# A change to a kernel

A Trainium2 kernel in raw Bass. Each change is traced through the code before it is run; then its result is given, and at the end why.

## The inputs

From the reference program:

~~~python
kernel_name = 'mk_gps_d1_gnn_r8_9b73bc'
~~~

The reference program's inputs, by name, type and shape:

~~~text
x: float32 [1250, 512]
src: int32 [21250]
dst: int32 [21250]
L0_gnn_gate_W: float32 [512, 4]
L0_gnn_gate_b: float32 [4]
L0_gnn_Wl: float32 [4, 2, 512, 512]
L0_gnn_bl: float32 [4, 2, 512]
L0_gnn_Wr: float32 [4, 2, 512, 512]
L0_mix_w_qkv: float32 [512, 1536]
L0_mix_w_out: float32 [512, 512]
L0_mix_b_out: float32 [512]
L0_ffn_gate_w: float32 [16, 512]
L0_ffn_expert_bias: float32 [16]
L0_ffn_shared_gate_up: float32 [1024, 512]
L0_ffn_shared_down: float32 [512, 512]
L0_ffn_expert_gate_up: float32 [16, 1024, 512]
L0_ffn_expert_down: float32 [16, 512, 512]
~~~

## The kernel

This version passes the check below. Parts that the changes do not touch are left out, as marked.

~~~python
import math
from contextlib import ExitStack
import concourse.bass as bass
from concourse import mybir
from concourse.alu_op_type import AluOpType as ALU
F32, F32R, BF16 = mybir.dt.float32, mybir.dt.float32r, mybir.dt.bfloat16
I16, I32, U32 = mybir.dt.int16, mybir.dt.int32, mybir.dt.uint32
ACT = mybir.ActivationFunctionType
AX = mybir.AxisListType
P = 128
N, D, E = 1250, 512, 21250
NT = math.ceil(N / P)
NP = NT * P
LAST = N - (NT - 1) * P
KD = D // P
CHUNKS = [(0, 428), (428, 426), (854, 426)]
EPS = 1e-5
CW = CHUNKS[0][1]
STEPS1 = len(CHUNKS) * 2 * KD
RING = 4
GRING = 3
# ... lines 22 to 38 left out
NE, TOPK, FF = 16, 3, 512
GU = 2 * FF
ROUTED = (TOPK * N + NE * P) // P
TILES = NT + ROUTED
ROW = 528
# ... lines 44 to 50 stand in the diff
    ctx = ExitStack()
    base = (nc.sbuf_base + 63) // 64 * 64
# ... lines 53 to 55 left out
    place = [0]
# ... lines 57 to 64 left out
    ident = here("ident", [P, P], F32)
    ones_row = here("ones_row", [1, P], F32)
    valid = here("valid", [P, NT], F32)
# ... lines 68 to 77 left out
    place[0] = X0 = (place[0] + 255) // 256 * 256
    X = here("X", [P, NT, D], F32)
    XN = here("XN", [P, NT, D], F32)
    XT = here("XT", [P, KD, NP], F32)
# ... lines 82 to 111 left out
    place[0] = R0
# ... lines 113 to 122 left out
    place[0] = R0
# ... lines 124 to 127 left out
    W = at("W", [P, 2, 2, KD, D], F32, place[0])
    WR = here("WR", [P, 2, 2, KD, D], F32R)
# ... lines 130 to 134 left out
    graw = [here(f"graw{i}", [P, CW], F32) for i in range(GRING)]
    slabs0 = place[0]
    place[0] = conv0
    slabs = [None, None] + [[here(f"slab{s}{i}", [P, n], F32R) for s, n in SLAB] for i in (2, 3)]
    assert place[0] <= slabs0 - GRING * CW * 4 and slabs0 + 2 * (2 * D + 2 * CW) * 4 <= nc.sbuf_usable_end - base
    place[0] = slabs0
    slabs[0:2] = [[here(f"slab{s}{i}", [P, n], F32R) for s, n in SLAB] for i in (0, 1)]
    place[0] = slabs0
    hs = [[here(f"hs{s}{i}", [P, KD, P], F32R) for s in "HL"] for i in range(2)]
    place[0] = slabs0
    g_out = [here(f"g_out{i}", [P, KD, P], F32) for i in range(2)]
    place[0] = X0 + NT * D * 4
    GUW = [here(f"GUW{s}", [P, 2, KD, GU], F32R) for s in "HL"]
    DNW = [here(f"DNW{s}", [P, 2, KD, D], F32R) for s in "HL"]
    raw = here("raw", [P, WB, D], F32)
    xg = here("xg", [P, ROW], F32)
    xt = [here(f"xt{s}", [P, KD, P], F32R) for s in "HL"]
    ht = [here(f"ht{s}", [P, KD, P], F32R) for s in "HL"]
    sig = here("sig", [P, FF], F32)
    ug = here("ug", [P, FF], F32)
    hid = here("hid", [P, FF], F32)
# ... lines 156 to 161 left out
    nt_i = here("nt_i", [P, NE + 1], I32)
    F0 = place[0]
    XR = here("XR", [P, NT, ROW], F32)
    xft = [here(f"xft{i}", [P, KD, P], F32) for i in range(2)]
    fg_raw = here("fg_raw", [NE, D], F32)
    fgT = here("fgT", [P, KD, NE], F32)
    fb = here("fb", [P, NE], F32)
    aff = here("aff", [P, NT, NE], F32)
    score = here("score", [P, NT, NE], F32)
    f8 = here("f8", [P, NT, 8], F32)
    f8i = here("f8i", [P, NT, 8], U32)
    f8f = here("f8f", [P, NT, 8], F32)
    io16 = here("io16", [P, NE], F32)
    pick = here("pick", [P, TOPK, NT, NE], F32)
    M = here("M", [P, NT + 1, NE], F32)
    pref = here("pref", [P, NT, NE], F32)
    tmp16 = here("tmp16", [P, NT, NE], F32)
    gsel = here("gsel", [P, TOPK, NT], F32)
    gsum = here("gsum", [P, 2, NT], F32)
    sl = here("sl", [P, TOPK, NT], F32)
    sl_u = here("sl_u", [P, TOPK, NT], U32)
    cnt = here("cnt", [P, 6, NE], F32)
    cnt_i = here("cnt_i", [P, NE], I32)
    upper = here("upper", [P, P], F32)
    ones2 = here("ones2", [P, P], F32)
    B = [ctx.enter_context(nc.psum_tensor(f"B{i}", [P, 512], F32)) for i in range(8)]
    gt = nc.dram_tensor("gt", [KD, P, NP], F32, kind="Internal").ap()
    slots = nc.dram_tensor("slots", [(TILES + 1) * P, ROW], F32, kind="Internal").ap()
    def sem(name):
        return ctx.enter_context(nc.semaphore(name))
    ready = {n: sem(n) for n in (
# ... lines 193 to 205 left out
        "t_chain", "xg_read", "f_nt", "waited",
    )}
    gt_out = [sem(f"gt_out{i}") for i in range(2)]
    g_in = [sem(f"g_in{i}") for i in range(GRING)]
    raw_in = [sem(f"raw_in{i}") for i in range(WB // RB)]
    S = ready
    block = ctx.enter_context(nc.Block())
    def cols(n):
        return slice(n * P, (n + 1) * P)
    def wait_first(eng, name, value):
        eng.wait_ge(S[name], value)
# ... lines 217 to 231 stand in the diff
                with eng.Fori(1, n):
                    tile(e, False)
        n = eng.value_load(nt_i[0:1, NE:NE + 1], min_val=1, max_val=NT)
        with eng.Fori(0, n):
            tile(None, False)
    @block.sync
    def _(sp):
        sp.wait_ge(S["x_in"], 1)
        sp.dma_start(X[:, 0:NT - 1, :], x[0:(NT - 1) * P, :].rearrange("(t p) d -> p t d", p=P)).then_inc(S["x_in"], 16)
        sp.dma_start(X[0:LAST, NT - 1, :], x[(NT - 1) * P:N, :]).then_inc(S["x_in"], 16)
# ... lines 242 to 259 left out
        def first_weights(e, half):
            for m, t in enumerate((wl, wr)):
                sp.dma_start(W[:, bass.ds(half, 1), m].rearrange("p o k n -> p (o k) n"),
                             t[bass.ds(e, 1), 0].rearrange("o (k p) n -> p (o k) n", p=P)).then_inc(S["w1_in"], 16)
        def second_weights(t, e, half, name):
            sp.dma_start(W[:, bass.ds(half, 1), 1].rearrange("p o k n -> p (o k) n"),
                         t[bass.ds(e, 1), 1].rearrange("o (k p) n -> p (o k) n", p=P)).then_inc(S[name], 16)
        sp.wait_ge(S["o_pe"], NT)
        first_weights(0, 0)
        for i in range(NT):
            sp.wait_ge(S["ag_done"], i + 1)
            sp.dma_start(gt[:, :, cols(i)].rearrange("k p n -> p k n"), g_out[i % 2][:, :, :]).then_inc(gt_out[i % 2], 16)
        for t in gt_out:
            sp.wait_ge(t, 16 * NT // 2)
        def expert_loads(e, last):
            half = e & 1
            for n in range(KD * len(CHUNKS)):
                (c, w), k = CHUNKS[n // KD], n % KD
                if n == GRING:
# ... lines 279 to 285 stand in the diff
            second_weights(wr, e, half, "wr2_in")
            if not last:
                wait_first(sp, "g_pe", e * NT + (NT + 2))
                first_weights(e + 1, (e + 1) & 1)
        with sp.Fori(0, GE - 1) as e:
            expert_loads(e, False)
# ... lines 292 to 302 stand in the diff
        sp.wait_ge(S["f_consts"], 1)
        sp.dma_start(slots[0:NP, :].rearrange("(t p) c -> p t c", p=P), XR[:, :, :]).then_inc(S["f_shared"], 16)
        def raw_blocks(e, r):
            w = ex_gu[bass.ds(e, 1), r * RB * P:(r + 1) * RB * P, :] if r < 2 else ex_dn[bass.ds(e, 1)]
            sp.dma_start(raw[:, r * RB:(r + 1) * RB, :], w.rearrange("o (q p) d -> p (o q) d", p=P)).then_inc(raw_in[r], 16)
        sp.wait_ge(S["f_shared"], 16)
        sp.dma_start(xg[:, :], slots[0:P, :]).then_inc(S["xg_in"], 16)
# ... lines 310 to 314 left out
        def next_rows():
            g = sp.snap(tile_no, min_val=0, max_val=TILES - 1)
            sp.wait_ge(S["xt_tpe"], g + 1)
# ... lines 318 to 324 stand in the diff
            next_rows()
            if i == 0:
                for r in range(WB // RB):
                    sp.wait_ge(S["prep_pe"], WB + (r + 1) * RB)
                    raw_blocks(1, r)
        with sp.Fori(1, NE - 1) as e:
            n = sp.value_load(nt_i[0:1, bass.ds(e, 1)], min_val=1, max_val=NT)
            next_rows()
            for r in range(WB // RB):
                sp.wait_ge(S["prep_pe"], e * WB + (WB + (r + 1) * RB))
# ... lines 335 to 343 left out
    def _(pool):
        done = [0]
        def link(ins):
            done[0] += 1
            ins.then_inc(S["pool_chain"], 1)
            pool.wait_ge(S["pool_chain"], done[0])
        imprecise = dict(allow_small_or_imprecise_dtypes=True)
        link(pool.memset(X[96:P, NT - 1, :], 0.0))
        pool.sem_inc(S["x_in"], 1)
# ... lines 353 to 358 left out
        link(pool.affine_select(out=ident[:, :], in_=ident[:, :], compare_op=ALU.not_equal, fill=1.0,
                                base=0, pattern=[[-1, P]], channel_multiplier=1))
        link(pool.memset(valid[:, :], 1.0))
        link(pool.affine_select(out=valid[:, :], in_=valid[:, :], compare_op=ALU.is_ge, fill=0.0,
                                base=N - 1, pattern=[[-P, NT]], channel_multiplier=-1))
# ... lines 364 to 375 left out
        pool.sem_inc(S["consts"], 1)
# ... lines 377 to 407 left out
        pool.sem_inc(S["f_consts"], 1)
# ... lines 409 to 412 left out
        link(pool.affine_select(out=upper[:, :], in_=upper[:, :], compare_op=ALU.is_gt, fill=0.0,
                                base=0, pattern=[[1, P]], channel_multiplier=-1))
# ... lines 415 to 417 left out
        pool.memset(nt_i[:, 0:1], NT)
        link(pool.memset(meta[:, :, 0], 0.0))
        pool.sem_inc(S["f_consts"], 1)
        fills = 3 + math.ceil((TILES + 1 - NT) / 8)
        pool.wait_ge(S["f_filled"], 16 * fills)
# ... lines 423 to 436 stand in the diff
            wait_first(pool, "y_done", g + 2)
            pool.indirect_dma_start(
                out=out, out_offset=bass.IndirectOffsetOnAxis(ap=y_tok[:, 0:1], axis=0),
                in_=y[:, :], in_offset=None, compute_op=ALU.add).then_inc(S["y_added"], 16)
# ... lines 441 to 449 stand in the diff
                tile()
        add_rows(pool.snap(tile_no, min_val=NT + NE, max_val=TILES))
    @block.scalar
    def _(act):
        act.wait_ge(S["var_done"], 1)
        act.activation(rstd[:, 1, :], rstd[:, 0, :], ACT.Sqrt).then_inc(S["std_done"], 1)
        act.preload_act_table(ACT.Exp)
        for i in range(NT):
            act.wait_ge(S["xt_pe"], i + 1)
            act.activation(XT[:, :, cols(i)], B[i % 2][:, :].rearrange("p (k n) -> p k n", k=KD),
                           ACT.Copy).then_inc(S["xt_done"], 1)
        act.wait_ge(S["ex_max"], 1)
        act.activation(lg[:, :, 0:GE], lg[:, :, 0:GE], ACT.Exp).then_inc(S["ex_exp"], 1)
        def window_pair(p):
            for w in (2 * p, 2 * p + 1):
                act.wait_ge(S["win_pe"], w + 1)
                act.activation(AT[:, :, w * WIN:(w + 1) * WIN],
                               B[6 + w % 2][:, 0:WC].rearrange("p (a w) -> p a w", a=NT), ACT.Copy).then_inc(S["win_done"], 1)
# ... lines 468 to 502 left out
        for i in range(NT):
# ... lines 504 to 507 left out
            if i + 2 < NT:
                act.activation(conv[i % 2][:, :, :], AT[:, :, cols(i + 2)], ACT.Copy).then_inc(S["conv_done"], 1)
# ... lines 510 to 513 left out
        def h_tile(e, u):
            wait_first(act, *hs_free(e, u))
            act.activation(hs[u % 2][0][:, :, :], HT[:, :, cols(u % NT)], ACT.Copy).then_inc(S["hs_h"], 1)
        with act.Fori(0, GE) as e:
            half = act.snap(e & 1, min_val=0, max_val=1)
            other = act.snap((e + 1) & 1, min_val=0, max_val=1)
            def relu(c):
                wait_first(act, "l1_pe", e * STEPS1 + (RING + (c + 1) * 2 * KD))
                at0, w = CHUNKS[c]
                for j in range(KD):
                    act.activation(HT[:, j, at0:at0 + w], B[4 * (c % 2) + j][:, 0:w], ACT.Relu,
                                   bias=b1[:, bass.ds(e * KD + j, 1)]).then_inc(S["h_done"], 1)
            act.wait_ge(S["w1_in"], e * 32 + 32)
            act.wait_ge(S["e_pe"], e * NT + 1)
            for n in range(STEPS1):
# ... lines 529 to 541 stand in the diff
                if n == STEPS1 // 2 + KD:
                    wait_first(act, "wl2_in", e * 16 + 16)
                    act.activation(WR[:, bass.ds(other, 1), 0].rearrange("p o k n -> p (o k) n"),
# ... lines 545 to 563 stand in the diff
                act.wait_ge(S["e_pe"], e * NT + i + 2)
                act.wait_ge(S["e_done"], e * NT + i + 1)
                act.activation(t1[i % 2][:, :], B[2 + i % 2][:, :], ACT.Copy,
                               scale=inv_nat[:, i:i + 1]).then_inc(S["e_scaled"], 1)
                if i + 2 < NT:
                    act.activation(conv[i % 2][:, :, :], AT[:, :, cols(i + 2)], ACT.Copy).then_inc(S["conv_done"], 1)
        act.wait_ge(S["f_var"], 1)
        act.activation(rstd[:, 1, :], rstd[:, 0, :], ACT.Sqrt).then_inc(S["f_std"], 1)
        act.preload_act_table(ACT.Sigmoid)
# ... lines 573 to 586 stand in the diff
            act.activation(xt[0][:, :, :], bank4(2), ACT.Copy).then_inc(S["xt_h"], 1)
        act.sem_inc(S["y_done"], 1)
        tile_no = act.alloc_register("act_tile")
        act.reg_mov(tile_no, 0)
        def rows(g):
# ... lines 592 to 594 left out
            act.activation(y[:, :], B[5][:, :], ACT.Copy, scale=y_gate[:, 0:1]).then_inc(S["y_done"], 1)
        def tile(e, first):
            g = act.snap(tile_no, min_val=0, max_val=TILES - 1)
            par = None if e is None else (e + 1) & 1
            def blocks(*qs):
                for q in qs if first else ():
                    wait_first(act, "prep_pe", e * WB + (WB + q + 1))
                    if q < GU // P:
# ... lines 603 to 609 stand in the diff
            act.activation(sig[:, :], B[0][:, :], ACT.Sigmoid).then_inc(S["sig_done"], 1)
            blocks(3, 4, 5, 6, 7)
            xt_high(g + 2)
# ... lines 613 to 619 stand in the diff
        rows(act.snap(tile_no, min_val=NT + NE, max_val=TILES))
    @block.vector
    def _(dve):
        done = [0]
        def link(ins):
            done[0] += 1
            ins.then_inc(S["chain"], 1)
            dve.wait_ge(S["chain"], done[0])
        def normalise(dest, var_sem, std_sem, done_sem):
            for i in range(NT):
                last = dve.bn_stats(stats[:, i, :], X[:, i, :])
            link(last)
            for i in range(NT):
                last = dve.bn_aggr(mv[:, i, :], stats[:, i, :])
            link(last)
            link(dve.tensor_scalar(rstd[:, 0, :], mv[:, :, 1], EPS, None, ALU.add))
            dve.sem_inc(S[var_sem], 1)
            dve.wait_ge(S[std_sem], 1)
            link(dve.reciprocal(rstd[:, 2, :], rstd[:, 1, :]))
            link(dve.tensor_tensor(rstd[:, 3, :], rstd[:, 2, :], rstd[:, 2, :], ALU.mult))
            link(dve.tensor_tensor(rstd[:, 3, :], rstd[:, 3, :], rstd[:, 0, :], ALU.mult))
            link(dve.tensor_scalar(rstd[:, 3, :], rstd[:, 3, :], -0.5, 1.5, ALU.mult, ALU.add))
            link(dve.tensor_tensor(rstd[:, 3, :], rstd[:, 3, :], rstd[:, 2, :], ALU.mult))
# ... lines 643 to 648 stand in the diff
        link(dve.tensor_copy(e_f[:, :, 0, :], e_raw[:, :, 0, :]))
        link(dve.tensor_copy(e_f[:, :, 1, :], e_int[:, :, 1, :]))
        link(dve.tensor_copy(e_f[:, :, 2, :], e_int[:, :, 0, :]))
        link(dve.scalar_tensor_tensor(e_f[:, :, 3, :], e_f[:, :, 2, :], float(KEY), e_f[:, :, 0, :],
                                      op0=ALU.mult, op1=ALU.add))
# ... lines 654 to 661 stand in the diff
        dve.tensor_copy(keyT[:, 0:P], T[:, 0, 0, :])
# ... lines 663 to 675 left out
        dve.sem_inc(S["edge_bounds"], 1)
# ... lines 677 to 780 left out
        for i in range(NT):
# ... lines 782 to 784 left out
            dve.reciprocal(inv_nat[:, i:i + 1], inv_nat[:, i:i + 1]).then_inc(S["ag_inv"], 1)
# ... lines 786 to 788 left out
        dve.sem_inc(S["g_done"], 2)
        dve.sem_inc(S["e_gated"], 2)
        dve.sem_inc(S["slab_l"], STEPS1)
        def rest(dest, source, high):
            return dve.tensor_tensor(dest, source, high.bitcast(F32), ALU.subtract)
        def second_rest(half, n):
            dve.wait_ge(S["w2_h"], n)
            place = [t[:, bass.ds(half, 1), m].rearrange("p o k n -> p (o k) n") for t, m in ((WR, 1), (W, 1), (WR, 0))]
            rest(*place).then_inc(S["w2_l"], 1)
        def h_tile(e, u):
            dve.wait_ge(S["hs_h"], e * (2 * NT) + (u + 1))
            rest(hs[u % 2][1][:, :, :], HT[:, :, cols(u % NT)], hs[u % 2][0][:, :, :]).then_inc(S["hs_l"], 1)
        with dve.Fori(0, GE) as e:
            half = dve.snap(e & 1, min_val=0, max_val=1)
            other = dve.snap((e + 1) & 1, min_val=0, max_val=1)
            for n in range(STEPS1):
# ... lines 805 to 824 stand in the diff
                low_counts(e * NT + (i + NT), i)
                dve.wait_ge(S["e_scaled"], e * NT + i + 1)
                dve.tensor_tensor(t1[i % 2][:, :], t1[i % 2][:, :], B[6 + i % 2][:, :], ALU.add).then_inc(S["e_chain"], 1)
                dve.wait_ge(S["e_chain"], e * NT + i + 1)
                dve.tensor_scalar(t1[i % 2][:, :], t1[i % 2][:, :], 0.0,
                                  coef[:, i, bass.ds(e, 1)], ALU.max, ALU.mult).then_inc(S["e_gated"], 1)
        dve.wait_ge(S["e_done"], GE * NT + 2)
        normalise(XR, "f_var", "f_std", "f_xn")
        def low_part(dest_l, dest_h, bank, done_sem):
            return dve.tensor_tensor(dest_l, bank, dest_h.bitcast(F32), ALU.subtract).then_inc(S[done_sem], 1)
        dve.wait_ge(S["fgt_pe"], 1)
        dve.tensor_copy(fgT[:, :, :], B[2][:, 0:KD * NE].rearrange("p (k e) -> p k e", e=NE)).then_inc(S["fgt_done"], 1)
# ... lines 837 to 843 stand in the diff
                ins.then_inc(S["t_chain"], 1)
# ... lines 845 to 852 left out
            step(6, dve.tensor_scalar(slot[:, :], slot[:, :], float(P), None, ALU.add))
            step(7, dve.tensor_reduce(meta[:, 0, 0:1], gprod[:, :], AX.X, ALU.add))
            dve.sem_inc(S["xg_read"], 1)
            dve.sem_inc(S["meta_done"], 1)
        dve.wait_ge(S["f_consts"], 2)
# ... lines 858 to 914 stand in the diff
        def tile(e, first):
            g = dve.snap(tile_no, min_val=0, max_val=TILES - 1)
            par = None if e is None else (e + 1) & 1
            def blocks(*qs):
                for q in qs if first else ():
# ... lines 920 to 926 stand in the diff
            blocks(3, 4, 5, 6)
            dve.wait_ge(S["t_chain"], g * STEPS + STEPS)
            dve.wait_ge(S["up_pe"], g + 1)
            dve.tensor_tensor(hid[:, :], ug[:, :], B[1][:, :], ALU.mult).then_inc(S["hid_done"], 1)
            blocks(7)
            dve.wait_ge(S["xt_h"], g + 2)
            low_part(xt[1][:, :, :], xt[0][:, :, :], bank4(2), "xt_l")
            dve.wait_ge(S["y_free"], g + 1)
            dve.wait_ge(S["y_done"], g + 1)
# ... lines 936 to 945 stand in the diff
    @block.tensor
    def _(pe):
        def product(bank, pairs, start=True, stop=True):
            todo = []
            for a, b in pairs:
                if isinstance(a, tuple):
                    todo += [(a[0], b[0]), (a[0], b[1]), (a[1], b[0])]
                else:
                    todo.append((a, b))
# ... lines 955 to 960 stand in the diff
        for g, n in ((0, P), (1, ET - P)):
            pe.transpose(T[:, g, 0, 0:n], e_f[0:n, g, 3, :], ident[0:n, 0:n])
            pe.transpose(T[:, g, 1, 0:n], e_f[0:n, g, 1, :], ident[0:n, 0:n])
            for k in range(2):
                c = k * ET + g * P
# ... lines 966 to 978 stand in the diff
        last.then_inc(S["edge_pe"], 1)
        pe.wait_ge(S["xt_done"], NT)
        pe.wait_ge(S["small_in"], 16 * (GE + 3))
        for i in range(NT):
            product(B[6][:, i * GE:(i + 1) * GE], [(XT[:, k, cols(i)], gw[:, k, :]) for k in range(KD)])\
                .then_inc(S["lg_pe"], 1)
        pe.transpose(B[7][:, 0:GE * KD], b1_rows[:, :], ident[0:GE * KD, 0:GE * KD]).then_inc(S["lg_pe"], 1)
# ... lines 986 to 1101 left out
        pe.sem_inc(S["l1_pe"], RING)
        pe.sem_inc(S["g_pe"], 2)
        pe.sem_inc(S["e_pe"], 1)
        with pe.Fori(0, GE) as e:
            half = pe.snap(e & 1, min_val=0, max_val=1)
            other = pe.snap((e + 1) & 1, min_val=0, max_val=1)
            pe.wait_ge(S["e_gated"], e * NT + 2)
            for n in range(STEPS1):
                chunk, k = n // (2 * KD), n % (2 * KD)
                c, w = CHUNKS[chunk]
                whi, wlo, xhi, xlo = slabs[n % RING]
                if chunk == 2 and k == 0:
                    pe.wait_ge(S["h_done"], e * 12 + 4)
                pe.wait_ge(S["slab_l"], e * STEPS1 + (STEPS1 + n + 1))
# ... lines 1116 to 1119 left out
                last.then_inc(S["l1_pe"], 1)
            def with_weights(bank, u, which, stop):
                pe.wait_ge(S["hs_l"], e * (2 * NT) + (u + 1))
                for k in range(KD):
                    rows = [t[:, k, :] for t in hs[u % 2]]
                    weights = [WR[:, bass.ds(which, 1), m, k, :].rearrange("p o n -> p (o n)") for m in range(2)]
                    for m, (a, b) in enumerate(parts(rows, weights)):
# ... lines 1127 to 1166 stand in the diff
            if 1 <= q <= NT:
                logits(q - 1)
        def transpose_rows(n):
            pe.wait_ge(S["xg_in"], n * 16)
            for k in range(KD):
# ... lines 1172 to 1181 stand in the diff
        pe.reg_mov(previous, 1)
        def split_product(bank, rows, weights, after):
# ... lines 1184 to 1190 left out
        def down(g, after=lambda k: None):
            pe.wait_ge(S["ht_l"], g + 1)
            pe.wait_ge(S["y_done"], g + 1)
            par = pe.snap(previous, min_val=0, max_val=1)
            split_product(B[5][:, :], ht, [lambda k, w=w: w[:, bass.ds(par, 1), k, :].rearrange("p o n -> p (o n)")
                                           for w in DNW], after).then_inc(S["dn_pe"], 1)
            after(KD - 1)
        def tile(e, first):
            g = pe.snap(tile_no, min_val=0, max_val=TILES - 1)
            ee = NE if e is None else e
            par = ee & 1
            def block(q):
# ... lines 1203 to 1209 stand in the diff
                split_product(B[half][:, :], xt,
                              [lambda k, w=w: w[:, bass.ds(par, 1), k, half * FF:(half + 1) * FF]
# ... lines 1212 to 1228 stand in the diff
        "L0_mix_w_qkv", "L0_mix_w_out", "L0_mix_b_out", "L0_ffn_gate_w", "L0_ffn_expert_bias",
        "L0_ffn_shared_gate_up", "L0_ffn_shared_down", "L0_ffn_expert_gate_up", "L0_ffn_expert_down"]
# ... lines 1231 to 1244 left out
~~~

## The check

Each version is built for the chip and then run in the instruction-level simulator with its race detector on. The run must end, and the outputs must be finite and agree with the reference within bounds. A version can fail by a data race, a semaphore race, a deadlock, NaN or inf, wrong values, a read of memory that it has not written, or a refusal by the build. The simulator fills memory that was never written with NaN and refuses most reads of bytes that still belong to an earlier tile.

## Change 1, to the kernel above

~~~diff
--- before.py
+++ after.py
@@ -44,7 +44,9 @@
 GCOL, SCOL, TCOL = D, D + 4, D + 8
 WB = GU // P + D // P
 RB = 4
-PREP_BANKS = (4, 6, 7)
+PREP_BANKS = (3, 4, 6, 7)
+PRING = len(PREP_BANKS)
+SHARED_APART = 6
 DUMP = N
 def program(nc, x, src, dst, gate_w, gate_b, wl, bl, wr, w_qkv, w_out, b_out, ffn_gate, ffn_bias,
             sh_gu, sh_dn, ex_gu, ex_dn, out):
@@ -217,15 +219,20 @@
         eng.sem_inc(S["waited"], 1)
     def hs_free(e, u):
         if u < 2:
-            return "l1_pe", e * STEPS1 + (RING + STEPS1)
+            return "l1_pe", e * STEPS1 + (RING + STEPS1 - 2)
         if u < NT + 2:
             return "g_pe", e * NT + (u + 1)
         return "e_pe", e * NT + (u - NT)
     def bank4(b):
         return B[b][:, :].rearrange("p (k n) -> p k n", k=KD)
-    def experts(eng, tile):
-        eng.wait_ge(S["f_nt"], 1)
-        with eng.Fori(0, NE) as e:
+    def experts(eng, tile, between=lambda i: None):
+        for i in range(SHARED_APART):
+            tile(0, i == 0)
+            between(i)
+        with eng.Fori(SHARED_APART, NT):
+            tile(0, False)
+        eng.wait_ge(S["f_slots"], 1)
+        with eng.Fori(1, NE) as e:
             n = eng.value_load(nt_i[0:1, bass.ds(e, 1)], min_val=1, max_val=NT)
             tile(e, True)
             with eng.If(n > 1):
@@ -279,7 +286,7 @@
                     wait_first(sp, "e_pe", e * NT + 1)
                     second_weights(wl, e, (e + 1) & 1, "wl2_in")
                     sp.dma_start(b2[0][:, :], bl[bass.ds(e, 1), 1, :]).then_inc(S["b2_in"], 16)
-                before = (n - GRING) // KD * 2 * KD + (n - GRING) % KD
+                before = (n - GRING) // KD * 2 * KD + KD + (n - GRING) % KD
                 wait_first(sp, "slab_l", e * STEPS1 + (STEPS1 + before + 1))
                 sp.dma_start(graw[n % GRING][:, 0:w], gt[k, :, c:c + w]).then_inc(g_in[n % GRING], 16)
             wait_first(sp, "slab_l", e * STEPS1 + 2 * STEPS1)
@@ -292,11 +299,11 @@
         expert_loads(GE - 1, True)
         sp.wait_ge(S["e_done"], GE * NT + 2)
         sp.wait_ge(S["conv_done"], (GE + 1) * NT)
+        sp.dma_start(fg_raw[:, :], ffn_gate).then_inc(S["f_small"], 16)
+        sp.dma_start(fb[:, :], ffn_bias.partition_broadcast(P)).then_inc(S["f_small"], 16)
         for r in range(WB // RB):
             w = sh_gu[r * RB * P:(r + 1) * RB * P, :] if r < 2 else sh_dn
             sp.dma_start(raw[:, r * RB:(r + 1) * RB, :], w.rearrange("(q p) d -> p q d", p=P)).then_inc(raw_in[r], 16)
-        sp.dma_start(fg_raw[:, :], ffn_gate).then_inc(S["f_small"], 16)
-        sp.dma_start(fb[:, :], ffn_bias.partition_broadcast(P)).then_inc(S["f_small"], 16)
         sp.dma_start(out[0:(NT - 1) * P, :].rearrange("(t p) d -> p t d", p=P), X[:, 0:NT - 1, :]).then_inc(S["f_filled"], 16)
         sp.dma_start(out[(NT - 1) * P:N, :], X[0:LAST, NT - 1, :]).then_inc(S["f_filled"], 16)
         sp.wait_ge(S["f_xn"], NT)
@@ -318,7 +325,6 @@
             sp.wait_ge(S["xg_read"], g + 1)
             sp.dma_start(xg[:, :], slots[bass.ds(g * P + P, P), :]).then_inc(S["xg_in"], 16)
             sp.reg_add(tile_no, tile_no, 1)
-        sp.wait_ge(S["f_nt"], 1)
         for i in range(NT):
             if i == NT - 1:
                 sp.wait_ge(S["f_placed"], 16 * NT * TOPK)
@@ -423,14 +429,16 @@
         pool.wait_ge(S["f_shared"], 16)
         tile_no = pool.alloc_register("pool_tile")
         pool.reg_mov(tile_no, 0)
-        def tile(scatter=None):
+        def tile(scatter=()):
             g = pool.snap(tile_no, min_val=0, max_val=TILES - 1)
-            if scatter is not None:
-                r = P if scatter < NT - 1 else LAST
+            for i in scatter:
+                if i == 0:
+                    pool.wait_ge(S["f_slots"], 1)
+                r = P if i < NT - 1 else LAST
                 for k in range(TOPK):
                     pool.indirect_dma_start(
-                        out=slots, out_offset=bass.IndirectOffsetOnAxis(ap=sl_u[0:r, k, scatter:scatter + 1], axis=0),
-                        in_=XR[0:r, scatter, :], in_offset=None).then_inc(S["f_placed"], 16)
+                        out=slots, out_offset=bass.IndirectOffsetOnAxis(ap=sl_u[0:r, k, i:i + 1], axis=0),
+                        in_=XR[0:r, i, :], in_offset=None).then_inc(S["f_placed"], 16)
             add_rows(g)
             pool.reg_add(tile_no, tile_no, 1)
         def add_rows(g):
@@ -441,9 +449,11 @@
             pool.wait_ge(S["y_added"], g * 16 + 16)
             pool.sem_inc(S["y_free"], 1)
         pool.sem_inc(S["y_free"], 1)
-        pool.wait_ge(S["f_slots"], 1)
-        for i in range(NT):
-            tile(i)
+        scattered = 0
+        for i in range(NT):
+            todo = max(0, (i - SHARED_APART + 2)) * NT // (NT - SHARED_APART)
+            tile(range(scattered, min(todo, NT)))
+            scattered = min(todo, NT)
         with pool.Fori(1, NE + 1) as e:
             n = pool.value_load(nt_i[0:1, bass.ds(e, 1)], min_val=1, max_val=NT)
             with pool.Fori(0, n):
@@ -529,13 +539,13 @@
                 (c, w), k = CHUNKS[n // (2 * KD)], n % (2 * KD)
                 wh, _, xh, _ = slabs[n % RING]
                 wait_first(act, "l1_pe", e * STEPS1 + (n + 1))
-                act.activation(wh[:, :], W[:, bass.ds(half, 1), k // KD, k % KD, :].rearrange("p o n -> p (o n)"), ACT.Copy)
-                if k < KD:
-                    g = n // (2 * KD) * KD + k
+                act.activation(wh[:, :], W[:, bass.ds(half, 1), 1 - k // KD, k % KD, :].rearrange("p o n -> p (o n)"), ACT.Copy)
+                if k >= KD:
+                    g = n // (2 * KD) * KD + k - KD
                     act.wait_ge(g_in[g % GRING], e * (16 * KD * len(CHUNKS) // GRING) + 16 * (g // GRING + 1))
                     source = graw[g % GRING][:, 0:w]
                 else:
-                    source = XT[:, k - KD, c:c + w]
+                    source = XT[:, k, c:c + w]
                 act.activation(xh[:, 0:w], source, ACT.Copy).then_inc(S["slab_h"], 1)
                 if n // (2 * KD) > 0 and k == 2:
                     relu(n // (2 * KD) - 1)
@@ -545,19 +555,23 @@
                                    W[:, bass.ds(other, 1), 1].rearrange("p o k n -> p (o k) n"), ACT.Copy).then_inc(S["w2_h"], 1)
                     act.wait_ge(S["b2_in"], e * 16 + 16)
                     act.activation(b2[1][:, :], b2[0][:, :], ACT.Copy).then_inc(S["w2_h"], 1)
+            act.wait_ge(S["h_done"], e * 12 + 8)
+            h_tile(e, 0)
+            h_tile(e, 1)
             relu(2)
             act.wait_ge(S["h_done"], e * 12 + 12)
-            h_tile(e, 0)
             for i in range(NT):
-                h_tile(e, i + 1)
+                if i >= 1:
+                    h_tile(e, i + 1)
                 act.wait_ge(S["g_pe"], e * NT + (i + 3))
                 act.activation(GH[:, i, :], B[4 + i % 2][:, :], ACT.Copy).then_inc(S["g_h"], 1)
                 if i < 2:
                     act.activation(conv[i][:, :, :], AT[:, :, cols(i)], ACT.Copy).then_inc(S["conv_done"], 1)
-                if i == 4:
-                    wait_first(act, "wr2_in", e * 16 + 16)
-                    act.activation(WR[:, bass.ds(half, 1), 0].rearrange("p o k n -> p (o k) n"),
-                                   W[:, bass.ds(half, 1), 1].rearrange("p o k n -> p (o k) n"), ACT.Copy).then_inc(S["w2_h"], 1)
+                if 4 <= i < 4 + KD:
+                    if i == 4:
+                        wait_first(act, "wr2_in", e * 16 + 16)
+                    act.activation(WR[:, bass.ds(half, 1), 0, i - 4].rearrange("p o n -> p (o n)"),
+                                   W[:, bass.ds(half, 1), 1, i - 4].rearrange("p o n -> p (o n)"), ACT.Copy).then_inc(S["w2_h"], 1)
             for i in range(NT):
                 if i + 1 < NT:
                     h_tile(e, NT + i + 1)
@@ -573,14 +587,14 @@
         for q in range(WB):
             act.wait_ge(S["prep_pe"], q + 1)
             dest = GUW[0][:, 0, :, cols(q)] if q < GU // P else DNW[0][:, 0, :, cols(q - GU // P)]
-            act.activation(dest, bank4(PREP_BANKS[q % 3]), ACT.Copy).then_inc(S["prep_h"], 1)
+            act.activation(dest, bank4(PREP_BANKS[q % PRING]), ACT.Copy).then_inc(S["prep_h"], 1)
             if 1 <= q <= NT:
                 act.wait_ge(S["f_tpe"], q)
                 act.activation(xft[(q - 1) % 2][:, :, :], bank4((q - 1) % 2), ACT.Copy).then_inc(S["f_tdone"], 1)
         act.wait_ge(S["xt_tpe"], 1)
         act.activation(xt[0][:, :, :], bank4(2), ACT.Copy).then_inc(S["xt_h"], 1)
         act.wait_ge(S["f_lg"], NT)
-        act.activation(aff[:, :, :], B[3][:, 0:NT * NE].rearrange("p (t e) -> p t e", e=NE),
+        act.activation(aff[:, :, :], B[5][:, 0:NT * NE].rearrange("p (t e) -> p t e", e=NE),
                        ACT.Sigmoid).then_inc(S["f_aff"], 1)
         def xt_high(n):
             act.wait_ge(S["xt_tpe"], n)
@@ -603,7 +617,7 @@
                         dest = GUW[0][:, bass.ds(par, 1), :, cols(q)]
                     else:
                         dest = DNW[0][:, bass.ds(par, 1), :, cols(q - GU // P)]
-                    act.activation(dest.rearrange("p o k n -> p (o k) n"), bank4(PREP_BANKS[q % 3]),
+                    act.activation(dest.rearrange("p o k n -> p (o k) n"), bank4(PREP_BANKS[q % PRING]),
                                    ACT.Copy).then_inc(S["prep_h"], 1)
             blocks(0, 1, 2)
             act.wait_ge(S["gate_pe"], g + 1)
@@ -613,7 +627,7 @@
             rows(g)
             blocks(8)
             act.wait_ge(S["h_tpe"], g + 1)
-            act.activation(ht[0][:, :, :], bank4(3), ACT.Copy).then_inc(S["ht_h"], 1)
+            act.activation(ht[0][:, :, :], bank4(2), ACT.Copy).then_inc(S["ht_h"], 1)
             blocks(9, 10, 11)
             act.reg_add(tile_no, tile_no, 1)
         experts(act, tile)
@@ -643,6 +657,8 @@
             for i in range(NT):
                 dve.tensor_scalar(dest[:, i, 0:D], X[:, i, :], mv[:, i, 0:1], rstd[:, 3, i:i + 1],
                                   ALU.subtract, ALU.mult).then_inc(S[done_sem], 1)
+        dve.wait_ge(S["x_in"], 33)
+        normalise(XN, "var_done", "std_done", "xn_done")
         dve.wait_ge(S["edge_in"], 6 * 16)
         link(dve.tensor_scalar(e_int[:, :, 0, :], e_raw[:, :, 1, :], 7, None, ALU.logical_shift_right))
         link(dve.tensor_scalar(e_int[:, :, 1, :], e_raw[:, :, 1, :], P - 1, None, ALU.bitwise_and))
@@ -654,8 +670,6 @@
         link(dve.tensor_reduce(e_mm[:, :, 0], e_f[:, :, 0, :], AX.X, ALU.min))
         link(dve.tensor_reduce(e_mm[:, :, 1], e_f[:, :, 0, :], AX.X, ALU.max))
         dve.sem_inc(S["edge_keys"], 1)
-        dve.wait_ge(S["x_in"], 33)
-        normalise(XN, "var_done", "std_done", "xn_done")
         dve.wait_ge(S["consts"], 1)
         dve.wait_ge(S["edge_pe"], 1)
         T = B[2][:, :].rearrange("p (g k t) -> p g k t", g=2, k=2)
@@ -805,20 +819,24 @@
                 (c, w), k = CHUNKS[n // (2 * KD)], n % (2 * KD)
                 wh, wlo, xh, xlo = slabs[n % RING]
                 dve.wait_ge(S["slab_h"], e * STEPS1 + (n + 1))
-                rest(wlo[:, :], W[:, bass.ds(half, 1), k // KD, k % KD, :].rearrange("p o n -> p (o n)"), wh[:, :])
-                source = graw[(n // (2 * KD) * KD + k) % GRING][:, 0:w] if k < KD else XT[:, k - KD, c:c + w]
+                rest(wlo[:, :], W[:, bass.ds(half, 1), 1 - k // KD, k % KD, :].rearrange("p o n -> p (o n)"), wh[:, :])
+                source = XT[:, k, c:c + w] if k < KD else graw[(n // (2 * KD) * KD + k - KD) % GRING][:, 0:w]
                 rest(xlo[:, 0:w], source, xh[:, 0:w]).then_inc(S["slab_l"], 1)
                 if n == STEPS1 // 2 + KD:
-                    second_rest(other, e * 3 + 1)
-                    dve.wait_ge(S["w2_h"], e * 3 + 2)
+                    second_rest(other, e * (2 + KD) + 1)
+                    dve.wait_ge(S["w2_h"], e * (2 + KD) + 2)
                     rest(b2[2][:, :], b2[0][:, :], b2[1][:, :]).then_inc(S["w2_l"], 1)
             h_tile(e, 0)
+            h_tile(e, 1)
             for i in range(NT):
-                h_tile(e, i + 1)
+                if i >= 1:
+                    h_tile(e, i + 1)
                 dve.wait_ge(S["g_h"], e * NT + i + 1)
                 rest(GL[:, i, :], B[4 + i % 2][:, :], GH[:, i, :]).then_inc(S["g_done"], 1)
-                if i == 4:
-                    second_rest(half, e * 3 + 3)
+                if 4 <= i < 4 + KD:
+                    dve.wait_ge(S["w2_h"], e * (2 + KD) + (i - 1))
+                    rest(*(t[:, bass.ds(half, 1), m, i - 4].rearrange("p o n -> p (o n)")
+                           for t, m in ((WR, 1), (W, 1), (WR, 0)))).then_inc(S["w2_l"], 1)
             for i in range(NT):
                 if i + 1 < NT:
                     h_tile(e, NT + i + 1)
@@ -837,7 +855,7 @@
         for q in range(WB):
             dve.wait_ge(S["prep_h"], q + 1)
             pair = [w[:, 0, :, cols(q)] for w in GUW] if q < GU // P else [w[:, 0, :, cols(q - GU // P)] for w in DNW]
-            low_part(pair[1], pair[0], bank4(PREP_BANKS[q % 3]), "prep_l")
+            low_part(pair[1], pair[0], bank4(PREP_BANKS[q % PRING]), "prep_l")
         STEPS = 8
         def gates(n, c):
             def step(k, ins):
@@ -858,57 +876,6 @@
         dve.wait_ge(S["xt_h"], 1)
         low_part(xt[1][:, :, :], xt[0][:, :, :], bank4(2), "xt_l")
         gates(1, 0)
-        dve.wait_ge(S["f_small"], 32)
-        dve.wait_ge(S["f_aff"], 1)
-        link(dve.tensor_tensor(score[:, :, :], aff[:, :, :], fb[:, :].unsqueeze(1).to_broadcast([P, NT, NE]), ALU.add))
-        for i in range(NT):
-            last = dve.max(f8[:, i, :], score[:, i, :])
-        link(last)
-        for i in range(NT):
-            last = dve.max_index(f8i[:, i, :], f8[:, i, :], score[:, i, :])
-        link(last)
-        link(dve.tensor_copy(f8f[:, :, :], f8i[:, :, :]))
-        for k in range(TOPK):
-            link(dve.tensor_tensor(pick[:, k, :, :], f8f[:, :, k:k + 1].to_broadcast([P, NT, NE]),
-                                   io16[:, :].unsqueeze(1).to_broadcast([P, NT, NE]), ALU.is_equal))
-            link(dve.tensor_tensor(tmp16[:, :, :], pick[:, k, :, :], aff[:, :, :], ALU.mult))
-            link(dve.tensor_reduce(gsel[:, k, :], tmp16[:, :, :], AX.X, ALU.add))
-        link(dve.tensor_tensor(gsum[:, 0, :], gsel[:, 0, :], gsel[:, 1, :], ALU.add))
-        link(dve.tensor_tensor(gsum[:, 0, :], gsum[:, 0, :], gsel[:, 2, :], ALU.add))
-        link(dve.tensor_scalar(gsum[:, 0, :], gsum[:, 0, :], 1e-9, None, ALU.add))
-        link(dve.reciprocal(gsum[:, 1, :], gsum[:, 0, :]))
-        dve.wait_ge(S["f_shared"], 16)
-        for k in range(TOPK):
-            link(dve.tensor_tensor(XR[:, :, GCOL + k], gsel[:, k, :], gsum[:, 1, :], ALU.mult))
-        link(dve.tensor_tensor(tmp16[:, :, :], pick[:, 0, :, :], pick[:, 1, :, :], ALU.add))
-        link(dve.tensor_tensor(tmp16[:, :, :], tmp16[:, :, :], pick[:, 2, :, :], ALU.add))
-        link(dve.tensor_tensor(M[:, 0:NT, :], tmp16[:, :, :], valid[:, :].unsqueeze(2).to_broadcast([P, NT, NE]), ALU.mult))
-        link(dve.memset(pref[:, 0, :], 0.0))
-        for i in range(1, NT):
-            link(dve.tensor_tensor(pref[:, i, :], pref[:, i - 1, :], M[:, i - 1, :], ALU.add))
-        link(dve.tensor_tensor(M[:, NT, :], pref[:, NT - 1, :], M[:, NT - 1, :], ALU.add))
-        dve.sem_inc(S["f_sel"], 1)
-        dve.wait_ge(S["f_rank"], 1)
-        counts = B[5][:, NT * NE:(NT + 1) * NE]
-        link(dve.tensor_scalar(cnt[:, 0, :], counts, float(P - 1), None, ALU.add))
-        link(dve.tensor_copy(cnt_i[:, :], cnt[:, 0, :]))
-        link(dve.tensor_scalar(cnt_i[:, :], cnt_i[:, :], 7, None, ALU.logical_shift_right))
-        link(dve.tensor_copy(cnt[:, 1, :], cnt_i[:, :]))
-        link(dve.tensor_scalar(cnt[:, 1, :], cnt[:, 1, :], 1.0, None, ALU.max))
-        link(dve.tensor_copy(nt_i[:, 1:NE + 1], cnt[:, 1, :]))
-        dve.sem_inc(S["f_nt"], 1)
-        link(dve.memset(cnt[:, 2, :], 1.0))
-        link(dve.tensor_tensor_scan(cnt[:, 3, :], cnt[:, 2, :], cnt[:, 1, :], float(NT), ALU.mult, ALU.add))
-        link(dve.tensor_tensor(cnt[:, 4, :], cnt[:, 3, :], cnt[:, 1, :], ALU.subtract))
-        link(dve.tensor_scalar(cnt[:, 4, :], cnt[:, 4, :], float(P), None, ALU.mult))
-        ranks = B[5][:, 0:NT * NE].rearrange("p (t e) -> p t e", e=NE)
-        link(dve.tensor_tensor(score[:, :, :], ranks, cnt[:, 4, :].unsqueeze(1).to_broadcast([P, NT, NE]), ALU.add))
-        for k in range(TOPK):
-            link(dve.tensor_tensor(tmp16[:, :, :], score[:, :, :], pick[:, k, :, :], ALU.mult))
-            link(dve.tensor_reduce(sl[:, k, :], tmp16[:, :, :], AX.X, ALU.add))
-            link(dve.tensor_copy(XR[:, :, SCOL + k], sl[:, k, :]))
-        link(dve.tensor_copy(sl_u[:, :, :], sl[:, :, :]))
-        dve.sem_inc(S["f_slots"], 1)
         dve.sem_inc(S["ht_l"], 1)
         tile_no = dve.alloc_register("dve_tile")
         dve.reg_mov(tile_no, 0)
@@ -920,7 +887,7 @@
                     dve.wait_ge(S["prep_h"], e * WB + (WB + q + 1))
                     ws, qq = (GUW, q) if q < GU // P else (DNW, q - GU // P)
                     pair = [w[:, bass.ds(par, 1), :, cols(qq)].rearrange("p o k n -> p (o k) n") for w in ws]
-                    low_part(pair[1], pair[0], bank4(PREP_BANKS[q % 3]), "prep_l")
+                    low_part(pair[1], pair[0], bank4(PREP_BANKS[q % PRING]), "prep_l")
             blocks(0, 1, 2)
             dve.wait_ge(S["sig_done"], g + 1)
             dve.tensor_tensor(ug[:, :], sig[:, :], B[0][:, :], ALU.mult).then_inc(S["t_chain"], 1)
@@ -936,10 +903,66 @@
             gates(g + 2, g * STEPS + STEPS)
             blocks(8)
             dve.wait_ge(S["ht_h"], g + 1)
-            low_part(ht[1][:, :, :], ht[0][:, :, :], bank4(3), "ht_l")
+            low_part(ht[1][:, :, :], ht[0][:, :, :], bank4(2), "ht_l")
             blocks(9, 10, 11)
             dve.reg_add(tile_no, tile_no, 1)
-        experts(dve, tile)
+        def choose():
+            dve.wait_ge(S["f_small"], 32)
+            dve.wait_ge(S["f_aff"], 1)
+            link(dve.tensor_tensor(score[:, :, :], aff[:, :, :], fb[:, :].unsqueeze(1).to_broadcast([P, NT, NE]), ALU.add))
+            for i in range(NT):
+                last = dve.max(f8[:, i, :], score[:, i, :])
+            link(last)
+            for i in range(NT):
+                last = dve.max_index(f8i[:, i, :], f8[:, i, :], score[:, i, :])
+            link(last)
+            link(dve.tensor_copy(f8f[:, :, :], f8i[:, :, :]))
+        def pick_gates():
+            for k in range(TOPK):
+                link(dve.tensor_tensor(pick[:, k, :, :], f8f[:, :, k:k + 1].to_broadcast([P, NT, NE]),
+                                       io16[:, :].unsqueeze(1).to_broadcast([P, NT, NE]), ALU.is_equal))
+                link(dve.tensor_tensor(tmp16[:, :, :], pick[:, k, :, :], aff[:, :, :], ALU.mult))
+                link(dve.tensor_reduce(gsel[:, k, :], tmp16[:, :, :], AX.X, ALU.add))
+        def count_picks():
+            link(dve.tensor_tensor(gsum[:, 0, :], gsel[:, 0, :], gsel[:, 1, :], ALU.add))
+            link(dve.tensor_tensor(gsum[:, 0, :], gsum[:, 0, :], gsel[:, 2, :], ALU.add))
+            link(dve.tensor_scalar(gsum[:, 0, :], gsum[:, 0, :], 1e-9, None, ALU.add))
+            link(dve.reciprocal(gsum[:, 1, :], gsum[:, 0, :]))
+            dve.wait_ge(S["f_shared"], 16)
+            for k in range(TOPK):
+                link(dve.tensor_tensor(XR[:, :, GCOL + k], gsel[:, k, :], gsum[:, 1, :], ALU.mult))
+            link(dve.tensor_tensor(tmp16[:, :, :], pick[:, 0, :, :], pick[:, 1, :, :], ALU.add))
+            link(dve.tensor_tensor(tmp16[:, :, :], tmp16[:, :, :], pick[:, 2, :, :], ALU.add))
+            link(dve.tensor_tensor(M[:, 0:NT, :], tmp16[:, :, :], valid[:, :].unsqueeze(2).to_broadcast([P, NT, NE]), ALU.mult))
+            link(dve.memset(pref[:, 0, :], 0.0))
+            for i in range(1, NT):
+                link(dve.tensor_tensor(pref[:, i, :], pref[:, i - 1, :], M[:, i - 1, :], ALU.add))
+            link(dve.tensor_tensor(M[:, NT, :], pref[:, NT - 1, :], M[:, NT - 1, :], ALU.add))
+            dve.sem_inc(S["f_sel"], 1)
+        def place():
+            dve.wait_ge(S["f_rank"], 1)
+            counts = B[3][:, NT * NE:(NT + 1) * NE]
+            link(dve.tensor_scalar(cnt[:, 0, :], counts, float(P - 1), None, ALU.add))
+            link(dve.tensor_copy(cnt_i[:, :], cnt[:, 0, :]))
+            link(dve.tensor_scalar(cnt_i[:, :], cnt_i[:, :], 7, None, ALU.logical_shift_right))
+            link(dve.tensor_copy(cnt[:, 1, :], cnt_i[:, :]))
+            link(dve.tensor_scalar(cnt[:, 1, :], cnt[:, 1, :], 1.0, None, ALU.max))
+            link(dve.tensor_copy(nt_i[:, 1:NE + 1], cnt[:, 1, :]))
+            dve.sem_inc(S["f_nt"], 1)
+            link(dve.memset(cnt[:, 2, :], 1.0))
+            link(dve.tensor_tensor_scan(cnt[:, 3, :], cnt[:, 2, :], cnt[:, 1, :], float(NT), ALU.mult, ALU.add))
+            link(dve.tensor_tensor(cnt[:, 4, :], cnt[:, 3, :], cnt[:, 1, :], ALU.subtract))
+            link(dve.tensor_scalar(cnt[:, 4, :], cnt[:, 4, :], float(P), None, ALU.mult))
+            ranks = B[3][:, 0:NT * NE].rearrange("p (t e) -> p t e", e=NE)
+            link(dve.tensor_tensor(score[:, :, :], ranks, cnt[:, 4, :].unsqueeze(1).to_broadcast([P, NT, NE]), ALU.add))
+            for k in range(TOPK):
+                link(dve.tensor_tensor(tmp16[:, :, :], score[:, :, :], pick[:, k, :, :], ALU.mult))
+                link(dve.tensor_reduce(sl[:, k, :], tmp16[:, :, :], AX.X, ALU.add))
+                link(dve.tensor_copy(XR[:, :, SCOL + k], sl[:, k, :]))
+            link(dve.tensor_copy(sl_u[:, :, :], sl[:, :, :]))
+            dve.sem_inc(S["f_slots"], 1)
+        routing = [choose, pick_gates, count_picks, lambda: None, lambda: None, place]
+        experts(dve, tile, lambda i: routing[i]())
         g = dve.snap(tile_no, min_val=NT + NE, max_val=TILES)
         dve.wait_ge(S["y_free"], g + 1)
         gates(g + 1, g * STEPS + STEPS - 1)
@@ -955,6 +978,14 @@
             for n, (a, b) in enumerate(todo):
                 last = pe.matmul(bank, a, b, start=start and n == 0, stop=stop and n == len(todo) - 1)
             return last
+        pe.wait_ge(S["consts"], 1)
+        for i in range(NT):
+            pe.wait_ge(S["xn_done"], i + 1)
+            if i >= 2:
+                pe.wait_ge(S["xt_done"], i - 1)
+            for k in range(KD):
+                last = pe.transpose(B[i % 2][:, cols(k)], XN[:, i, cols(k)], ident[:, :])
+            last.then_inc(S["xt_pe"], 1)
         pe.wait_ge(S["edge_keys"], 1)
         pe.wait_ge(S["consts"], 1)
         T = B[2][:, :].rearrange("p (g k t) -> p g k t", g=2, k=2)
@@ -966,13 +997,6 @@
                 last = pe.matmul(B[3][0:NW, c:c + n], e_mm[0:n, g, k:k + 1].to_broadcast([n, NW]), ident[0:n, 0:n],
                                  start=True, stop=True)
         last.then_inc(S["edge_pe"], 1)
-        for i in range(NT):
-            pe.wait_ge(S["xn_done"], i + 1)
-            if i >= 2:
-                pe.wait_ge(S["xt_done"], i - 1)
-            for k in range(KD):
-                last = pe.transpose(B[i % 2][:, cols(k)], XN[:, i, cols(k)], ident[:, :])
-            last.then_inc(S["xt_pe"], 1)
         pe.wait_ge(S["edge_bounds"], 1)
         for k in range(3):
             last = pe.matmul(B[4][0:1, k * NW:(k + 1) * NW], lohi[:, 2 + k:3 + k], ident[0:NW, 0:NW], start=True, stop=True)
@@ -1127,40 +1151,41 @@
                         last = pe.matmul(bank, a, b, start=k == 0 and m == 0, stop=stop and k == KD - 1 and m == 2)
                 return last
             pe.wait_ge(S["h_done"], e * 12 + 8)
-            pe.wait_ge(S["w2_l"], e * 3 + 1)
+            pe.wait_ge(S["w2_l"], e * (2 + KD) + 1)
             for i in range(NT):
                 pe.wait_ge(S["g_done"], e * NT + i + 1)
                 with_weights(B[4 + i % 2][:, :], i, other, True).then_inc(S["g_pe"], 1)
-            pe.wait_ge(S["g_done"], e * NT + NT + 2)
-            pe.wait_ge(S["w2_l"], e * 3 + 3)
+            pe.wait_ge(S["w2_l"], e * (2 + KD) + (2 + KD))
             for i in range(NT):
                 pe.wait_ge(S["e_gated"], e * NT + i + 1)
                 with_weights(B[6 + i % 2][:, :], NT + i, half, False)
                 for m in range(2):
                     pe.matmul(B[6 + i % 2][:, :], ones_k[:, :], b2[1 + m][:, :], start=False, stop=m == 1)
+                if i == 0:
+                    pe.wait_ge(S["g_done"], e * NT + NT + 2)
                 aggregate(e * NT + (i + NT), i, B[2 + i % 2][:, :], GH, GL).then_inc(S["e_pe"], 1)
         pe.wait_ge(S["e_gated"], GE * NT + 2)
         pe.wait_ge(S["f_small"], 32)
         for k in range(KD):
             last = pe.transpose(B[2][:, k * NE:(k + 1) * NE], fg_raw[:, cols(k)], ident[0:NE, 0:NE])
         last.then_inc(S["fgt_pe"], 1)
-        pe.wait_ge(S["f_xn"], NT)
         pe.wait_ge(S["fgt_done"], 1)
         def weight_block(q):
             for k in range(KD):
-                last = pe.transpose(B[PREP_BANKS[q % 3]][:, cols(k)], raw[:, q, cols(k)], ident[:, :])
+                last = pe.transpose(B[PREP_BANKS[q % PRING]][:, cols(k)], raw[:, q, cols(k)], ident[:, :])
             last.then_inc(S["prep_pe"], 1)
         def logits(i):
             pe.wait_ge(S["f_tdone"], i + 1)
-            product(B[3][:, i * NE:(i + 1) * NE], [(xft[i % 2][:, k, :], fgT[:, k, :]) for k in range(KD)])\
+            product(B[5][:, i * NE:(i + 1) * NE], [(xft[i % 2][:, k, :], fgT[:, k, :]) for k in range(KD)])\
                 .then_inc(S["f_lg"], 1)
         for q in range(WB):
             if q % RB == 0:
                 pe.wait_ge(raw_in[q // RB], 16)
-            if q >= 3:
-                pe.wait_ge(S["prep_l"], q - 2)
+            if q >= PRING:
+                pe.wait_ge(S["prep_l"], q - PRING + 1)
             weight_block(q)
             if q < NT:
+                pe.wait_ge(S["f_xn"], q + 1)
                 for k in range(KD):
                     last = pe.transpose(B[q % 2][:, cols(k)], XR[:, q, cols(k)], ident[:, :])
                 last.then_inc(S["f_tpe"], 1)
@@ -1172,10 +1197,6 @@
                 last = pe.transpose(B[2][:, cols(k)], xg[:, cols(k)], ident[:, :])
             last.then_inc(S["xt_tpe"], 1)
         transpose_rows(1)
-        pe.wait_ge(S["f_sel"], 1)
-        product(B[5][:, 0:NT * NE], [(upper[:, :], M[:, 0:NT, :].rearrange("p t e -> p (t e)")),
-                                     (ones2[:, :], pref[:, :, :].rearrange("p t e -> p (t e)"))])
-        product(B[5][:, NT * NE:(NT + 1) * NE], [(ones2[:, :], M[:, NT, :])]).then_inc(S["f_rank"], 1)
         tile_no = pe.alloc_register("pe_tile")
         pe.reg_mov(tile_no, 0)
         previous = pe.alloc_register("pe_previous")
@@ -1203,7 +1224,7 @@
                 if first:
                     if q % RB == 0:
                         pe.wait_ge(raw_in[q // RB], e * 16 + 32)
-                    pe.wait_ge(S["prep_l"], e * WB + (WB + q - 2))
+                    pe.wait_ge(S["prep_l"], e * WB + (WB + q - PRING + 1))
                     weight_block(q)
             pe.wait_ge(S["xt_l"], g + 1)
             for half, done in ((0, "gate_pe"), (1, "up_pe")):
@@ -1212,17 +1233,26 @@
                                .rearrange("p o n -> p (o n)") for w in GUW],
                               lambda k: block(half * KD + k)).then_inc(S[done], 1)
                 block(half * KD + KD - 1)
+            pe.wait_ge(S["ht_l"], g + 1)
             transpose_rows(g + 2)
-            down(g, lambda k: block(2 * KD + k) if k < KD - 1 else None)
+            down(g, lambda k: block(2 * KD + k))
             pe.reg_mov(previous, par)
             pe.wait_ge(S["hid_done"], g + 1)
+            pe.wait_ge(S["xt_l"], g + 2)
             for k in range(KD):
-                last = pe.transpose(B[3][:, cols(k)], hid[:, cols(k)], ident[:, :])
+                last = pe.transpose(B[2][:, cols(k)], hid[:, cols(k)], ident[:, :])
             last.then_inc(S["h_tpe"], 1)
-            block(WB - 1)
             pe.reg_add(tile_no, tile_no, 1)
         pe.wait_ge(S["prep_l"], WB)
-        experts(pe, tile)
+        pe.wait_ge(S["f_aff"], 1)
+        def between(i):
+            if i != SHARED_APART - 2:
+                return
+            pe.wait_ge(S["f_sel"], 1)
+            product(B[3][:, 0:NT * NE], [(upper[:, :], M[:, 0:NT, :].rearrange("p t e -> p (t e)")),
+                                         (ones2[:, :], pref[:, :, :].rearrange("p t e -> p (t e)"))])
+            product(B[3][:, NT * NE:(NT + 1) * NE], [(ones2[:, :], M[:, NT, :])]).then_inc(S["f_rank"], 1)
+        experts(pe, tile, between)
         down(pe.snap(tile_no, min_val=NT + NE, max_val=TILES))
     ctx.close()
 _INS = ["x", "src", "dst", "L0_gnn_gate_W", "L0_gnn_gate_b", "L0_gnn_Wl", "L0_gnn_bl", "L0_gnn_Wr",
~~~

### Trace

1. Hunks in order.
- Constants: `PREP_BANKS` gains bank 3 (PRING=4), and `SHARED_APART=6` is added. WB=12, NT=10, STEPS1=24, KD=4.
- `hs_free` waits two steps less. `experts` unrolls six shared tiles with `between`, loops 6..9, waits `f_slots`, then runs experts 1..15.
- SP: `before` gains KD, the `fg_raw`/`fb` loads move up, and the `f_nt` wait goes.
- Pool: scatters spread over later shared tiles, with the `f_slots` wait inside.
- ACT: the two halves of each layer-1 chunk swap, two `h_tile` calls precede `relu(2)`, the second `WR` half is copied in KD pieces, logits are read from B5, and `ht` from B2.
- DVE: node normalise comes first, pieces match ACT, and routing becomes `choose`, `pick_gates`, `count_picks`, `place`; ranks in B3.
- PE: node transposes come first, `g_done` and `f_xn` waits move, ranks go in `between(4)`, and hidden rows are transposed into B2.

2. Early reorder. DVE waits `x_in` 33, fed by 1 from Pool and 32 from two DMAs. `var_done` releases ACT's Sqrt, and `std_done` returns. PE transposes into B0/B1, with `xt_done` i-1 guarding reuse; ACT drains them right after the Sqrt. Edge work uses B2/B3 afterwards. No engine shown waits on an edge signal ahead of these, so there is no cycle. Layouts at `R0` are left out; X, XN and XT are consecutive.

3. Graw ring. Load n reuses the slot of g=n-3, now consumed at step (g//4)*8+4+g%4. n=3: before=4, and g=0 is used at step 4. n=11: g=8, step 20, before=20. n=0: -3//4=-1, so -8+4+1=-3, the previous expert's step 21; its g=9 is chunk 2, k=5, step 21. `slab_l` starts at 24, so e=0 passes. ACT and DVE both use `1 - k // KD`, pairing wr with XT and wl with graw. The sum is unchanged.

4. Do the earlier `hs` writes hit live slabs? `hs` takes 4×2048=8192 bytes from slabs0. Slabs 0 and 1 take 7552 each, so `hs[1]` reaches into slab 1. Last readers are steps 20 and 21. `l1_pe` starts at 4 and is 4+22=26 after step 21; the wait is 4+24-2=26. Slabs 2 and 3 live at conv0. DVE's low half follows `hs_h`, so it inherits this order.

5. Columns. `h_tile` 0 and 1 read HT columns 0..255, inside chunk 0 (0..427), after `h_done` e*12+8. `relu(2)` writes from 854, so there is no overlap with DVE's concurrent read. u=2 waits `g_pe` e*10+3, meaning product 0 is done with `hs[0]`. DVE makes the same tile sequence as ACT.

6. `w2` counts. ACT increments 1 (other), 2 (b2), 3..6 (pieces). DVE waits +1, +2, then i-1 for i=4..7: 3,4,5,6. PE waits 1, then 2+KD=6. The next load into W[half,1] is the next expert's wl2, behind `e_pe`, hence behind all six. `bass.ds(half, 1), 0, i - 4` leaves p,o,n, which fits the rearrange.

7. PE's moved `g_done`. The first `with_weights` of the second layer writes B6, whose `relu(1)` reader is covered by `h_done` +8. Aggregation reads GH/GL and writes B2, and now follows `g_done` NT+2. ACT reaches those `g_h` increments after `relu(2)`, so B2/B3 are drained.

8. Weight prep, four banks. Block q waits for q-4: `prep_l` e*12+12+q-3. Twelve divides by four, so block 0 follows the prior set's block 8 in bank 3. Inside `down`, blocks 8..11 wait for 4..7, which DVE finishes before needing `dn_pe`. Block 11 no longer needs block 8, so moving it into `down` is not circular. Does ACT overwrite `DNW[(e+1)&1]` while `down` reads it? ACT's `blocks(8)` follows `rows(g)`; its waits are in lines left out, but that position is unchanged.

9. B2 shared by rows and hidden. Tile g: PE waits `ht_l` g+1 (one initial increment, so tile g-1 is drained), writes rows, `xt_tpe` rises, and ACT then DVE drain to `xt_l` g+2. PE waits exactly `xt_l` g+2 before the hidden transposes. DVE reaches that `xt_l` after `hid` and block 7, neither of which needs `h_tpe`. At g=0: initial `ht_l`=1, `xt_l`=1. Closed both ways, with no two engines in the bank together.

10. B5 and B3. Logits go to B5; `down(0)` comes after `f_aff`, so ACT has read them. PE writes ranks to B3 after tile 4 and `f_sel`; DVE issued `f_sel` after tile 2, past tile 0's block 8 readings. Tiles 5..9 have `first` false, so nothing writes B3 until expert 1, which PE enters only after `f_slots`, which follows DVE's reads of ranks. The two rank products are closed groups in succession, so clearing bits is harmless.

11. Early prep: could PE write B3 before the last expert drains? `e_gated` GE*NT+2 and `fgt_done`, which DVE gives after normalising XR, stand before it. `f_xn` q+1 covers each row transpose. xft reuse is ordered by logits(q-2) and `f_tpe`.

12. Routing cycle. Pool's cumulative scatter target is (i-4)*10//4: i=5 gives 2, then 5, 7, 10. Pool tile 5 waits `f_slots` before add_rows(5). DVE tile 5 needs `y_free` 6, which is the initial 1 plus add_rows(0..4). `place` needs `f_rank` from PE after tile 4. None of these need add_rows(5). SP's i=9 waits for 30 scatters, all issued by Pool tile 8, which needs only tile 7's rows. PE tile 9 then gets tile 10's rows.

13. Removed `f_nt` waits. SP loads `nt_i` after `f_placed`, issued by Pool after `f_slots`; the other engines wait `f_slots`, and nt_i was written earlier on DVE. Entry 0 is no longer needed by `experts`.

14. Python forms. `link` counts in straight-line code, and `between` runs only in the unrolled part. `place` as a DVE function shadows a list not used there (`second_rest` has its own local). e=0 gives integer `par`, as the None path already did for PE. XR's gate columns are written after `f_shared`. Six extra register snaps per engine are added; SP and Pool already unroll ten. The builder's register limit is not printed.

15. Weighing: no ordering fault is found. The riskiest new access is the hidden transpose into B2, closed by `pe.wait_ge(S["xt_l"], g + 2)` with `pe.wait_ge(S["ht_l"], g + 1)` for the other direction. Residual doubt lies in left-out layouts and register pressure. The forecast is a pass.

Verdict before the run: it passes the check (chance of passing: 86 in 100).

### Result

The version passed the check.

## Why change 1 passed

A near version deadlocked:

~~~text
DeadlockException: Deadlock detected!
simulate(): machine quiescent with 7 timeline(s) still parked — deadlock:
  Core 0: ACT waits for PE, PE waits for DVE, DVE waits for ACT.
  The program has branches, so an instruction said to be still to come may never run.
  Core 0: ACT is stuck at I-2028 (Activation, kernel.py:601): xt_tpe (Sem197) is 1 and must be >= 2. PE I-10425 (Matmult, kernel.py:1197) would add 1, but comes 4 instructions after I-12140, where PE is stuck; 9 more instructions would add to it.
[cut]
~~~

From that version to this one:

~~~diff
--- before.py
+++ after.py
@@ -877,4 +877,5 @@
         low_part(xt[1][:, :, :], xt[0][:, :, :], bank4(2), "xt_l")
         gates(1, 0)
+        dve.sem_inc(S["ht_l"], 1)
         tile_no = dve.alloc_register("dve_tile")
         dve.reg_mov(tile_no, 0)
@@ -961,5 +962,4 @@
             link(dve.tensor_copy(sl_u[:, :, :], sl[:, :, :]))
             dve.sem_inc(S["f_slots"], 1)
-            dve.sem_inc(S["ht_l"], 1)
         routing = [choose, pick_gates, count_picks, lambda: None, lambda: None, place]
         experts(dve, tile, lambda i: routing[i]())
~~~

It holds because PE's tile 0 finds a credit already on `ht_l`. The change puts `pe.wait_ge(S["ht_l"], g + 1)` ahead of `transpose_rows(g + 2)`, since rows and hidden values now share B2. At g=0 that needs one increment before any hidden tile exists. `dve.sem_inc(S["ht_l"], 1)`, left in straight line after `gates(1, 0)`, gives it.

The near version put that increment at the end of `place`, which DVE runs only after its tile 5. The message shows ACT stuck with `xt_tpe` at 1, needing 2. That is `xt_high(g + 2)` at g=0. PE, which would add to it, is stuck just before the row transposes, likely on `ht_l`; the printed part does not name that semaphore. DVE in tile 0 then likely waits at `xt_h` 2 for ACT. So DVE never reaches tile 5, and the three-engine ring matches the message.

The deciding rule comes from the code: a wait in tile 0 must be met by an increment that the signalling engine issues before needing anything that depends on work behind that wait. In the earlier kernel the same increment followed the routing, but all the routing preceded `experts(dve, tile)`.

On a chip. No chip run of this version is shown, and a pass in the simulator leaves that open.

The trace in hindsight. The forecast was right. Step 9 decided it: "initial `ht_l`=1, `xt_l`=1" is the credit that the near version lacked, and the step also shows that the later `xt_l` does not need `h_tpe`. Step 12 supports it with the routing order.

Step 14 is false in "Six extra register snaps per engine". ACT, DVE and PE each gain seven traced tile bodies, six unrolled and one in `Fori(SHARED_APART, NT)`. PE also takes a `snap(previous` in each `down`.

Steps 2, 8 and 14 left doubts on unprinted lines: the layout at `R0`, the waits in `rows`, and the register limit. The pass settles these for the simulator and the build only.

To carry over. When preparatory work moves from before a loop into its iterations, check that each semaphore's initial credit is still issued before the first iteration that waits for it. Do this above all where a new first-iteration wait guards a PSUM bank that two uses now share.
